# A change to a kernel

A Trainium2 kernel in Tile. Each change is traced through the code before it is run; then its result is given, and at the end why.

## The inputs

The reference program's inputs, by name, type and shape:

~~~text
L0_attn_x: float32 [8, 1024, 256]
L0_attn_W_kv_down: float32 [256, 128]
L0_attn_W_k_up: float32 [128, 256]
L0_attn_W_v_up: float32 [128, 256]
L0_attn_W_q: float32 [256, 256]
L0_attn_W_q_rope: float32 [256, 32]
L0_attn_W_k_rope: float32 [128, 32]
L0_attn_W_o: float32 [256, 256]
L0_ffn_wqkv: float32 [2, 256, 1536]
L0_ffn_q_scale: float32 [2, 64]
L0_ffn_k_scale: float32 [2, 64]
L0_ffn_wo: float32 [2, 512, 256]
L0_ffn_ln_g: float32 [2, 256]
L0_ffn_ln_b: float32 [2, 256]
L0_ffn_w1: float32 [2, 256, 1364]
L0_ffn_b1: float32 [2, 1364]
L0_ffn_w2: float32 [2, 682, 256]
L0_ffn_b2: float32 [2, 256]
~~~

## The kernel

This version passes the check below. Parts that the changes do not touch are left out, as marked.

~~~python
import itertools
import math
from contextlib import ExitStack
import numpy as np
import concourse.bass as bass
import concourse.tile as tile
from concourse import mybir
from concourse._compat import with_exitstack
from concourse.masks import make_identity
F32 = mybir.dt.float32
AF = mybir.ActivationFunctionType
ALU = mybir.AluOpType
AX = mybir.AxisListType
PSUM = bass.MemoryType.PSUM
P = 128
D = 256
T = 1024
NT = T // P
# ... lines 19 to 21 left out
NH, HD, DR = 16, 16, 32
NPAIR = NH // 2
KD = HD + DR
VW = HD + 1
SCALE = 1.0 / math.sqrt(HD + DR)
QS = -SCALE
LOW, HIGH = 1e-30, 1e10
TURN = 1e17
DEPTH, HEADS, DH, WINDOW = 2, 8, 64, 128
INNER = HEADS * DH
HID = int(D * 4 * 2 / 3)
HCH = [(i, min(P, HID - i)) for i in range(0, HID, P)]
NHC = len(HCH)
CH = 512
NCH = T // CH
class Evacuate:
    def __init__(self, nc, pattern):
        self.nc, self.pattern, self.n = nc, pattern, 0
    def __call__(self, out, in_):
# ... lines 41 to 44 left out
        else:
            self.nc.scalar.copy(out, in_)
# ... lines 47 to 74 left out
):
    nc = tc.nc
    B = x.shape[0]
    const = ctx.enter_context(tc.tile_pool(name="const", bufs=1))
    dram = ctx.enter_context(tc.tile_pool(name="dram", bufs=1, space=bass.MemoryType.DRAM))
    ident = const.tile([P, P], F32, name="ident")
    make_identity(nc, ident)
    half = const.tile([P, 16], F32, name="half")
    nc.gpsimd.memset(half, -0.5)
    x2d = [dram.tile([P, NT, D], F32, tag=f"x2d{b}", name=f"x2d{b}") for b in range(B)]
# ... lines 85 to 88 left out
    def norm_some(xt, n, dst, off, wide, tag, small, psum, evac, b):
# ... lines 90 to 92 left out
            nc.vector.bn_stats(st, xt[:, t, :])
            nc.vector.bn_aggr(mv[:, t, :], st)
        ve = small.tile([P, n], F32, tag="ve", name=f"ve{b}")
        nc.vector.tensor_scalar(ve, mv[:, :, 1], EPS, None, ALU.add)
        rstd = small.tile([P, n], F32, tag="rstd", name=f"rstd{b}")
        rsqrt(rstd, ve, n)
        for g in range(n // 4):
            xn = wide.tile([P, 4, D], F32, tag=tag, name=f"xn{b}_{g}")
            for i in range(4):
                t = 4 * g + i
                nc.vector.tensor_scalar(
                    xn[:, i, :], xt[:, t, :], mv[:, t, 0:1], rstd[:, t : t + 1], ALU.subtract, ALU.mult
                )
            for c in range(2):
                ps = psum.tile([P, 512], F32, tag="mm", name=f"psn{b}_{g}_{c}")
                for i in range(4):
                    nc.tensor.transpose(ps[:, i * P : (i + 1) * P], xn[:, i, c * P : (c + 1) * P], ident)
                evac(dst[:, c, off + g * 512 : off + (g + 1) * 512], ps)
    def mla(ctx: ExitStack, verdict):
        wp = ctx.enter_context(tc.tile_pool(name="w_mla", bufs=1))
        p1 = ctx.enter_context(tc.tile_pool(name="p1", bufs=1))
        even = ctx.enter_context(tc.tile_pool(name="even", bufs=1))
        xp = ctx.enter_context(tc.tile_pool(name="x_mla", bufs=3))
        odd = ctx.enter_context(tc.tile_pool(name="odd", bufs=1))
        late = ctx.enter_context(tc.tile_pool(name="late", bufs=1))
        small = ctx.enter_context(tc.tile_pool(name="small1", bufs=2))
        pscore = ctx.enter_context(tc.tile_pool(name="pscore", bufs=2, space=PSUM))
        pacc = ctx.enter_context(tc.tile_pool(name="pacc", bufs=1, space=PSUM))
        psum = ctx.enter_context(tc.tile_pool(name="psum1", bufs=2, space=PSUM))
        of = (even, odd)
        on_v, on_a = Evacuate(nc, "v"), Evacuate(nc, "a")
        HALF = [slice(n * 512, (n + 1) * 512) for n in range(2)]
        def load_x(b):
            xt = xp.tile([P, NT, D], F32, tag="x", name=f"x{b}")
            for g in range(2):
                nc.sync.dma_start(
                    xt[:, 4 * g : 4 * g + 4, :],
# ... lines 130 to 135 stand in the diff
        wqrope = wp.tile([P, 2, DR], F32, name="wqrope")
        wkrope = wp.tile([P, DR], F32, name="wkrope")
        nc.scalar.dma_start(wqrope, W_q_rope.rearrange("(c p) d -> p c d", p=P))
        nc.scalar.dma_start(wkrope, W_k_rope)
        tab = wp.tile([P, 2, T], F32, name="tab")
        nc.scalar.dma_start(tab, rope_tab)
        wqnat = wp.tile([P, 2, D], F32, name="wqnat")
        nc.sync.dma_start(wqnat, W_q.rearrange("(c p) d -> p c d", p=P))
        wknat = wp.tile([P, D], F32, name="wknat")
        nc.sync.dma_start(wknat, W_k_up)
        wv = wp.tile([P, D], F32, name="wv")
        nc.sync.dma_start(wv, W_v_up)
        wout = late.tile([P, 2, D], F32, name="wout")
        nc.sync.dma_start(wout, W_o.rearrange("(c p) d -> p c d", p=P))
        wqr = wp.tile([P, 2, P], F32, name="wqr")
        wkr = wp.tile([P, 1, P], F32, name="wkr")
        HR = DR // 2
        for dst, src, plain in ((wqr, wqrope, (1, 1, 0, 0)), (wkr, wkrope.unsqueeze(1), (1, 0, 1, 0))):
            for n, same in enumerate(plain):
                for a in range(2):
# ... lines 156 to 172 stand in the diff
            nc.gpsimd.memset(t[:, :, : NH * VW].rearrange("p t (h d) -> p t h d", d=VW)[..., HD:], 1.0)
            nc.gpsimd.memset(t[:, :, NH * VW :], 1.0)
            vs.append(t)
        ers = [late.tile([P, 1280 + 2048 * c], F32, name=f"er{c}") for c in range(2)]
        most = wp.tile([P, B * 12], F32, name="most")
        least = wp.tile([P, B * 12], F32, name="least")
# ... lines 179 to 184 stand in the diff
                b = self.b
                if part == 0:
                    if n == 0:
                        self.found = []
                    self.mv = small.tile([P, 4, 2], F32, tag="mv", name=f"mv{b}_{n}")
                mv = self.mv
                st = small.tile([P, 2, 6], F32, tag="bnst", name=f"bnst{b}_{n}_{part}")
                for i in range(2):
                    nc.vector.bn_stats(st[:, i], self.x[:, 4 * n + 2 * part + i, :])
                for i in range(2):
                    nc.vector.bn_aggr(mv[:, 2 * part + i, :], st[:, i])
                if part == 0:
                    return
                ve = small.tile([P, 4], F32, tag="ve", name=f"ve{b}_{n}")
                nc.vector.tensor_scalar(ve, mv[:, :, 1], EPS, None, ALU.add)
                rstd = small.tile([P, 4], F32, tag="rstd", name=f"rstd{b}_{n}")
                rsqrt(rstd, ve, 4)
                self.found.append((mv, rstd))
            def normalise(self, n, part):
                mv, rstd = self.found[n]
                if part == 0:
                    if n == 0:
                        self.xn = []
                    self.xn.append(p1.tile([P, 4, D], F32, tag="xn", name=f"xn{self.b}_{n}", bufs=3))
                xn = self.xn[n]
                for i in (2 * part, 2 * part + 1):
                    nc.vector.tensor_scalar(
                        xn[:, i, :], self.x[:, 4 * n + i, :], mv[:, i, 0:1], rstd[:, i : i + 1],
                        ALU.subtract, ALU.mult,
                    )
            def turn(self, n):
                if n == 0:
                    self.xnT = p1.tile([P, 2, T], F32, tag="xnT", name=f"xnT{self.b}")
# ... lines 218 to 269 stand in the diff
                )
# ... lines 271 to 284 stand in the diff
                if q0 == kb * P:
                    nc.gpsimd.affine_select(
                        out=er[:, :P], in_=er[:, :P], pattern=[[1, P]],
                        compare_op=ALU.is_ge, fill=0.0, base=0, channel_multiplier=-1,
                    )
            def start(self):
                b = self.b
# ... lines 292 to 338 stand in the diff
                    self.onat[:, 4 * c : 4 * c + 4, 4 * g : 4 * g + 4, :], ps[:, :, :, :HD],
# ... lines 340 to 400 stand in the diff
        line, done = [], []
        with tc.manual_schedule(engines={E.PE, E.DVE, E.Activation, E.Pool}):
            for b in range(B + 1):
                for step in range(len(units) if b < B else 9):
# ... lines 405 to 425 stand in the diff
        nc.vector.tensor_scalar(ok[:, 1, :], least, 1 / TURN, None, ALU.is_ge)
        verdict.add(ok.rearrange("p m n -> p (m n)"), "turn")
    ST = CH // P
    NF = HID // P
    FULL = NF * P
    REST = HID - FULL
    def local(ctx: ExitStack, verdict):
        wa = ctx.enter_context(tc.tile_pool(name="w_att", bufs=1))
        small = ctx.enter_context(tc.tile_pool(name="small3", bufs=4))
        px = ctx.enter_context(tc.tile_pool(name="l_x", bufs=3))
        pxT = ctx.enter_context(tc.tile_pool(name="l_xT", bufs=2))
        p1 = ctx.enter_context(tc.tile_pool(name="l1", bufs=1))
        p2 = ctx.enter_context(tc.tile_pool(name="l2", bufs=2))
        ppair = [ctx.enter_context(tc.tile_pool(name="pair0", bufs=1, space=PSUM))]
        psum = ctx.enter_context(tc.tile_pool(name="psum3", bufs=3, space=PSUM))
        ppair.append(ctx.enter_context(tc.tile_pool(name="pair1", bufs=1, space=PSUM)))
        pacc = ctx.enter_context(tc.tile_pool(name="pacc3", bufs=1, space=PSUM))
        evac = Evacuate(nc, "a")
        ones = p1.tile([P, 32], F32, name="ones_l")
        nc.gpsimd.memset(ones, 1.0)
        rest_hid = p1.tile([P, CH], F32, name="rest_hid")
        nc.gpsimd.memset(rest_hid, 0.0)
        nc.gpsimd.memset(rest_hid[32:64], 1.0)
        stats = p1.tile([P, 2, B * DEPTH * NT], F32, name="stats")
        xs = [dram.tile([P, NT, D], F32, tag=f"xs{b}", name=f"xs{b}") for b in range(B)]
        ys = [dram.tile([T + 1, D], F32, tag=f"y{i}", name=f"y{i}") for i in range(3)]
        zero = p1.tile([1, P], F32, name="zero")
        nc.gpsimd.memset(zero, 0.0)
        for y in ys:
            nc.sync.dma_start(y[0:1, P:], zero)
        H = DH // 2
        def load_attention(l):
            w = {}
            w["qkv"] = wa.tile([P, 2, 3 * INNER], F32, tag="qkv", name=f"l_qkv{l}")
            nc.sync.dma_start(w["qkv"], wqkv[l].rearrange("(c p) e -> p c e", p=P))
            for name, src in (("cos", xpos_cos), ("sin", xpos_sin)):
# ... lines 462 to 464 left out
                for i, sc_ in enumerate((q_scale, k_scale)):
# ... lines 466 to 470 left out
                nc.vector.tensor_tensor(
                    w[name], w[name], f.unsqueeze(1).to_broadcast([P, NT, 2, DH]), ALU.mult
                )
            return w
        def load_o(l):
            w = wa.tile([P, 4, D], F32, tag="o", name=f"l_o{l}")
# ... lines 477 to 484 left out
        def load_mlp(l):
# ... lines 486 to 488 left out
            w["2"] = wa.tile([P, NF + 1, D], F32, tag="2", name=f"l_2{l}")
# ... lines 490 to 508 left out
            with nc.allow_non_contiguous_dma(reason="columns of biases, once"):
# ... lines 510 to 521 left out
        def load_x2(b, n):
            xt = p1.tile([P, ST, D], F32, tag="x2", name=f"x2_{b}_{n}")
            nc.sync.dma_start(xt, x2d[b][:, ST * n : ST * n + ST])
            return xt
        def statistics(t, key):
# ... lines 527 to 532 left out
            nc.vector.tensor_scalar(ve, mv[:, :, 1], EPS, None, ALU.add)
# ... lines 534 to 536 left out
        def normalise(t, found):
            mv, rstd = found
            for i in range(ST):
                nc.vector.tensor_scalar(
                    t[:, i, :], t[:, i, :], mv[:, i, 0:1], rstd[:, i : i + 1], ALU.subtract, ALU.mult
                )
        def turn(dst, off, t, key, w=None):
            for c in range(2):
                ps = psum.tile([P, CH], F32, tag="mm", name=f"pst{key}_{c}")
                for i in range(ST):
                    nc.tensor.transpose(ps[:, i * P : (i + 1) * P], t[:, i, c * P : (c + 1) * P], ident)
                if w is None:
                    evac(dst[:, c, off : off + CH], ps)
                else:
                    nc.scalar.activation(
                        dst[:, c, off : off + CH], ps, AF.Identity, scale=w["gain"][:, c : c + 1],
                        bias=w["shift"][:, c : c + 1],
                    )
        def stream(b, l):
            xs_ = px.tile([P, NT, D], F32, tag="xs", name=f"xs{b}_{l}")
            parts = [slice(ST * n, ST * n + ST) for n in range(NCH)]
            for part in parts:
                nc.sync.dma_start(xs_[:, part], (xs if l else x2d)[b][:, part])
            yield
            if l == 0:
                found = [statistics(xs_[:, part], f"s{b}_{n}") for n, part in enumerate(parts)]
            yield
            if l == 0:
                for part, f in zip(parts, found):
                    normalise(xs_[:, part], f)
            yield
            xT = pxT.tile([P, 2, T + 1], F32, tag="xT", name=f"xT{b}_{l}")
            nc.gpsimd.memset(xT[:, 1, 0:1], 0.0)
            for n in range(NCH):
                turn(xT, 1 + n * CH, xs_[:, parts[n]], f"s{b}_{l}_{n}")
                yield xs_, xT
        qT = p1.tile([P, 4, T], F32, name="qT")
        pairs = [pool.tile([P, 4, 2 * P], F32, name=f"pair{i}") for i, pool in enumerate(ppair)]
# ... lines 575 to 577 left out
        class Pass:
            def __init__(self, n, l, b, w, x_, xT):
                self.n, self.l, self.b, self.w, self.x_, self.xT = n, l, b, w, x_, xT
                self.y = ys[n % 3]
                self.hs, self.rot, self.vs, self.kTs, self.pts, self.oTs = {}, {}, {}, {}, {}, {}
# ... lines 583 to 586 left out
            def qk(self, i):
# ... lines 588 to 599 left out
                nc.vector.tensor_tensor(t1, qk, A[:, i].unsqueeze(2).to_broadcast([P, 2, HEADS, DH]), ALU.mult)
                t2 = p1.tile([P, 2, HEADS, DH], F32, tag="t2", name=f"t2{key}")
                for lo, hi in ((0, H), (H, 0)):
                    nc.vector.tensor_tensor(
                        t2[:, :, :, lo : lo + H], qk[:, :, :, hi : hi + H],
                        S[:, i, :, lo : lo + H].unsqueeze(2).to_broadcast([P, 2, HEADS, H]), ALU.mult,
                    )
                ss = small.tile([P, 2, HEADS], F32, tag="ss", name=f"ss{key}")
                nc.vector.tensor_reduce(ss, sq, AX.X, ALU.add)
# ... lines 609 to 611 left out
                nc.gpsimd.tensor_tensor(t1, t1, t2, ALU.add)
                nc.gpsimd.tensor_tensor(t1, t1, rn.unsqueeze(3).to_broadcast([P, 2, HEADS, DH]), ALU.mult)
                self.rot[i] = t1
            def v(self, i):
                key = self.key(i)
                pv = psum.tile([P, INNER], F32, tag="mm", name=f"pv{key}")
# ... lines 618 to 623 left out
            def transposes(self, i):
                key = self.key(i)
                self.kTs[i] = p1.tile([P, 4, P], F32, tag="kT", name=f"kT{key}", bufs=2)
                r = self.rot.pop(i)
                for n, dst in ((0, qT[:, :, i * P : (i + 1) * P]), (1, self.kTs[i])):
                    ps = psum.tile([P, 4, P], F32, tag="mm", name=f"psq{key}_{n}")
                    flat = r[:, n].rearrange("p h d -> p (h d)")
                    for c in range(4):
                        nc.tensor.transpose(ps[:, c, :], flat[:, c * P : (c + 1) * P], ident)
                    evac(dst, ps)
            def scores(self, i):
                n = 2 if i + 1 < NT else 1
                kT = self.kTs.pop(i)
                self.pts[i] = []
                for g in range(2):
                    key = f"{self.key(i)}_{g}"
                    flat = next(turns)
                    for c in range(2):
                        for j in range(2):
                            rows = slice(64 * j, 64 * j + DH)
                            for t in range(4):
                                keys = slice(32 * t, 32 * t + 32)
                                q0, q1 = 32 * t, min(32 * t + 32 + P, n * P)
                                nc.tensor.matmul(
                                    flat[keys, 2 * j + c, q0:q1], kT[rows, 2 * g + c, keys],
                                    qT[rows, 2 * g + c, i * P + q0 : i * P + q1], start=True, stop=True,
                                )
                    pt = p1.tile([P, 4, 2 * P], F32, tag="pt", name=f"pt{key}", bufs=5)
                    nc.scalar.activation(pt[:, :, : n * P], flat[:, :, : n * P], AF.Exp, scale=-1.0)
                    nc.gpsimd.affine_select(
                        out=pt[:, :, :P], in_=pt[:, :, :P], pattern=[[0, 4], [1, P]],
                        compare_op=ALU.is_ge, fill=0.0, base=0, channel_multiplier=-1,
                    )
                    if n == 2:
                        nc.gpsimd.affine_select(
                            out=pt[:, :, P:], in_=pt[:, :, P:], pattern=[[0, 4], [-1, P]],
                            compare_op=ALU.is_ge, fill=0.0, base=0, channel_multiplier=1,
                        )
                    self.pts[i].append(pt)
            def values(self, i):
                key, vs, pts, oTs = self.key(i), self.vs, self.pts, self.oTs
                blocks = [(i - 1, P)] if i else []
                blocks.append((i, 0))
                o = pacc.tile([P, 2, 2, P], F32, tag="acc", name=f"o{key}")
                s = psum.tile([P, 2, P], F32, tag="mm", name=f"s{key}")
                for g in range(2):
                    for a in range(3):
                        for m, off in blocks:
                            for j in range(4):
                                h = 4 * g + j
                                rows = slice(32 * j, 32 * j + 32)
                                if a < 2:
                                    left = vs[m][:, h * DH + a * 32 : h * DH + a * 32 + 32]
                                nc.tensor.matmul(
                                    o[rows, g, a, :] if a < 2 else s[rows, g, :],
                                    left if a < 2 else ones,
                                    pts[m][g][:, 2 * (j % 2) + j // 2, off : off + P],
                                    start=(m == blocks[0][0]), stop=(m == i),
                                )
                rs = p2.tile([P, 2, P], F32, tag="lrs", name=f"rs{key}")
                nc.vector.reciprocal(rs, s)
                if i % 2 == 0:
                    oTs[i // 2] = p2.tile([P, 4, 2 * P], F32, tag="oT", name=f"oT{key}")
                at = self.n * NT + i
                nc.vector.tensor_reduce(stats[:, 1, at : at + 1], s, AX.XY, ALU.add)
                nc.vector.tensor_tensor(
                    oTs[i // 2][:, :, (i % 2) * P : (i % 2 + 1) * P].rearrange("p (g a) q -> p g a q", g=2),
                    o, rs.unsqueeze(2).to_broadcast([P, 2, 2, P]), ALU.mult,
                )
                nc.vector.tensor_reduce(stats[:, 0, at : at + 1], rs, AX.XY, ALU.add)
                if i:
                    del vs[i - 1], pts[i - 1]
            def output(self, n):
                oT = self.oTs.pop(n)
                x_, y, key = self.x_, self.y, f"{self.b}_{self.l}"
                two = slice(2 * n, 2 * n + 2)
                ps = psum.tile([P, 2, D], F32, tag="mm", name=f"psw{key}_{n}")
                for i in range(2):
                    for c in range(4):
                        nc.tensor.matmul(
                            ps[:, i, :], oT[:, c, i * P : (i + 1) * P], self.w["o"][:, c, :],
                            start=(c == 0), stop=(c == 3),
                        )
                nc.vector.tensor_tensor(x_[:, two], ps, x_[:, two], ALU.add)
                rows = slice(2 * n * P, (2 * n + 2) * P)
                nc.sync.dma_start(y[rows, :P].rearrange("(t p) d -> p t d", p=P), x_[:, two, :P])
                rows = slice(2 * n * P + 1, (2 * n + 2) * P + 1)
                nc.sync.dma_start(y[rows, P:].rearrange("(t p) d -> p t d", p=P), x_[:, two, P:])
                m, o = divmod(2 * n + 2, ST)
                if o == 0:
                    self.hs[m - 1] = p2.tile([P, ST, D], F32, tag="h", name=f"h{key}_{m - 1}")
                    rows = slice((m - 1) * CH, m * CH)
# ... lines 716 to 733 left out
        def mlp():
# ... lines 735 to 741 left out
            for k, (q, n) in enumerate(chunks):
# ... lines 743 to 746 left out
                    ps = psum.tile([P, CH], F32, tag="mm", name=f"ag{key}_{i}")
# ... lines 748 to 773 left out
                for g in range(ST // 2):
                    two = slice(ST * n + 2 * g, ST * n + 2 * g + 2)
                    ps = psum.tile([P, 2, D], F32, tag="mm", name=f"psy{key}_{g}")
                    for t in range(2):
                        cols = slice((2 * g + t) * P, (2 * g + t + 1) * P)
# ... lines 779 to 782 left out
                    part = slice(ST * n + 2 * g, ST * n + 2 * g + 2)
                    if l + 1 < DEPTH:
                        nc.sync.dma_start(xs[b][:, part], x_[:, part])
                    else:
                        rows = slice(n * CH + 2 * g * P, n * CH + (2 * g + 2) * P)
# ... lines 788 to 808 left out
        for _ in range(3 + NCH):
# ... lines 810 to 812 left out
        units = mlp()
# ... lines 814 to 820 left out
        with tc.manual_schedule(engines={E.PE, E.DVE, E.Activation, E.Pool}):
            for step in range(windows + LAG):
# ... lines 823 to 830 left out
                late = step < windows and n and i == 0 and b == 0
# ... lines 832 to 860 left out
    def general_mla(ctx: ExitStack):
        wp = ctx.enter_context(tc.tile_pool(name="w_mla", bufs=1))
        xp = ctx.enter_context(tc.tile_pool(name="x_mla", bufs=2))
        p1 = ctx.enter_context(tc.tile_pool(name="p1", bufs=1))
        p2 = ctx.enter_context(tc.tile_pool(name="p2", bufs=2))
        small = ctx.enter_context(tc.tile_pool(name="small1", bufs=4))
        psum = ctx.enter_context(tc.tile_pool(name="psum1", bufs=3, space=PSUM))
# ... lines 868 to 877 left out
        wkvd = wp.tile([P, 2, P], F32, name="wkvd")
# ... lines 879 to 883 left out
        wq = wp.tile([P, 2, NPAIR, P], F32, name="wq")
        wk = wp.tile([P, NPAIR, P], F32, name="wk")
# ... lines 886 to 888 left out
        with nc.allow_non_contiguous_dma(reason="weights, once"):
            for c in range(2):
                rows = slice(c * P, (c + 1) * P)
# ... lines 892 to 914 left out
        wv = wp.tile([P, D], F32, name="wv")
        nc.sync.dma_start(wv, W_v_up)
        wout = wp.tile([P, 2, D], F32, name="wout")
        nc.sync.dma_start(wout, W_o.rearrange("(c p) d -> p c d", p=P))
        mask = wp.tile([P, T], F32, name="mask")
# ... lines 920 to 924 left out
        def rope(dst, wa, wb, rhs, scale, name):
            k = len(rhs)
            for n in range(2):
                cols = slice(n * 512, (n + 1) * 512)
                parts = []
                for w, tab, s in ((wa, cosT, "a"), (wb, sinT, "b")):
                    ps = psum.tile([P, 512], F32, tag="mm", name=f"ps{name}{s}{n}")
# ... lines 932 to 937 left out
        for b in range(B):
            xnT = p2.tile([P, 2, T], F32, tag="xnT", name=f"xnT{b}")
            norm_transposed(xt, xnT, 0, p2, "xn", small, psum, evac, f"a{b}")
            ckvT = p2.tile([P, T], F32, tag="ckvT", name=f"ckvT{b}")
            for n in range(2):
                cols = slice(n * 512, (n + 1) * 512)
                ps = psum.tile([P, 512], F32, tag="mm", name=f"psc{b}_{n}")
# ... lines 945 to 947 left out
            rq = p2.tile([P, T], F32, tag="rq", name=f"rq{b}")
            rope(rq, [wqa[:, 0, :], wqa[:, 1, :]], [wqb[:, 0, :], wqb[:, 1, :]],
                 [xnT[:, 0, :], xnT[:, 1, :]], QS, f"q{b}_")
            rk = p2.tile([P, T], F32, tag="rk", name=f"rk{b}")
# ... lines 952 to 954 left out
                ps = psum.tile([P, 512], F32, tag="mm", name=f"psv{b}_{g}")
# ... lines 956 to 963 left out
            for pr in range(NPAIR):
                qp = p2.tile([P, T], F32, tag="qp", name=f"qp{b}_{pr}")
                kp = p2.tile([P, T], F32, tag="kp", name=f"kp{b}_{pr}")
                for n in range(2):
                    cols = slice(n * 512, (n + 1) * 512)
                    ps = psum.tile([P, 512], F32, tag="mm", name=f"psk{b}_{pr}_{n}")
                    nc.tensor.matmul(ps, wk[:, pr, :], ckvT[:, cols], start=True, stop=True)
                    nc.vector.tensor_tensor(kp[:, cols], ps, rk[:, cols], ALU.add)
                    ps = psum.tile([P, 512], F32, tag="mm", name=f"psq{b}_{pr}_{n}")
# ... lines 973 to 977 left out
                acc = psum.tile([P, NT, 2, HD], F32, tag="acc", name=f"acc{b}_{pr}", bufs=1)
                sums = small.tile([P, NT, 2], F32, tag="sums", name=f"sums{b}_{pr}")
                for qt in range(NT):
                    nk = (qt + 1) * P
                    scs = []
                    for j in range(2):
                        rows = slice(64 * j, 64 * j + KD)
                        sc = psum.tile([P, T], F32, tag="big", name=f"sc{b}_{pr}_{qt}_{j}", bufs=2)
# ... lines 986 to 991 left out
                    for j, sc in enumerate(scs):
                        h = 2 * pr + j
                        key = f"{b}_{h}_{qt}"
                        pt = p2.tile([P, T], F32, tag="p", name=f"p{key}", bufs=3)
# ... lines 996 to 1006 left out
                            ps = psum.tile([P, 512], F32, tag="mm", name=f"pst{key}_{g0}")
# ... lines 1008 to 1025 left out
            for t in range(NT):
                ps = psum.tile([P, 512], F32, tag="mm", name=f"pso{b}_{t}")
                for c in range(2):
                    nc.tensor.transpose(ps[:, c * P : (c + 1) * P], onat[:, t, c * P : (c + 1) * P], ident)
                oT = p2.tile([P, 2, P], F32, tag="oT", name=f"oT{b}_{t}")
                evac(oT.rearrange("p c t -> p (c t)"), ps[:, :D])
                ps = psum.tile([P, 512], F32, tag="mm", name=f"psx{b}_{t}")
# ... lines 1033 to 1086 left out
    def general_local(ctx: ExitStack):
        p1 = ctx.enter_context(tc.tile_pool(name="f1", bufs=1))
        p2 = ctx.enter_context(tc.tile_pool(name="f2", bufs=2))
        p3 = ctx.enter_context(tc.tile_pool(name="f3", bufs=3))
        small = ctx.enter_context(tc.tile_pool(name="small2", bufs=4))
        psum = ctx.enter_context(tc.tile_pool(name="psum2", bufs=3, space=PSUM))
        evac = Evacuate(nc, "va")
        mask = p1.tile([P, 2, WINDOW], F32, name="mask2")
# ... lines 1095 to 1115 left out
        def window(l, b, w, xT, before):
# ... lines 1117 to 1126 left out
            pv = psum.tile([P, INNER], F32, tag="mm", name=f"pv{key}")
# ... lines 1128 to 1154 left out
            for i, pool in ((0, p2), (1, p3)):
                ps = psum.tile([P, 4, P], F32, tag="mm", name=f"psq{key}_{i}")
                flat = rot[:, i].rearrange("p h d -> p (h d)")
# ... lines 1158 to 1166 left out
            acc = psum.tile([P, HEADS, DH], F32, tag="acc", name=f"acc{key}", bufs=1)
            sums = small.tile([P, HEADS], F32, tag="wsums", name=f"sums{key}")
            for g in range(2):
                sc = psum.tile([P, 4, 2, WINDOW], F32, tag="big", name=f"sc{key}_{g}", bufs=2)
# ... lines 1171 to 1189 left out
                    ps = psum.tile([P, 4, P], F32, tag="mm", name=f"pst{key}_{g}_{i0}")
# ... lines 1191 to 1210 left out
                oT = p1.tile([P, 4, CH], F32, tag="oT", name=f"oT{b}_{l}_{n}")
                for i in range(CH // P):
                    kv, o = window(l, b, n * (CH // P) + i, xT, kv)
                    ps = psum.tile([P, 4, P], F32, tag="mm", name=f"pso{b}_{l}_{n}_{i}")
# ... lines 1215 to 1219 left out
                    ps = psum.tile([P, CH], F32, tag="mm", name=f"psw{b}_{l}_{n}_{m}")
# ... lines 1221 to 1233 left out
                mu = psum.tile([P, CH], F32, tag="mm", name=f"mu{key}")
# ... lines 1235 to 1241 left out
                var = psum.tile([P, 4], F32, tag="mm", name=f"var{key}")
# ... lines 1243 to 1255 left out
                rb = psum.tile([P, CH], F32, tag="mm", name=f"rb{key}")
# ... lines 1257 to 1278 left out
                    ps = psum.tile([P, CH], F32, tag="mm", name=f"psy{key}_{o}")
# ... lines 1280 to 1296 left out
                ps = psum.tile([P, 2, D], F32, tag="mm", name=f"psf{b}_{g}")
# ... lines 1298 to 1337 left out
    with tc.tile_pool(name="psum_v", bufs=1, space=PSUM) as psum:
        ps = psum.tile([1, 1], F32, name="psbad")
        nc.tensor.matmul(ps, bad, column, start=True, stop=True)
        nc.vector.tensor_copy(count, ps)
    taken = nc.values_load(count[0:1, 0:1], min_val=0, max_val=P)
    with tc.If(taken > 0):
        with ExitStack() as one:
            general_mla(one)
        with ExitStack() as weights:
# ... lines 1347 to 1349 left out
            with tc.tile_pool(name="rawtables", bufs=1) as tmp:
# ... lines 1351 to 1368 left out
    scale = base[None, :] ** ((t.astype(np.float64) - T // 2) / (WINDOW // 2))[:, None]
# ... lines 1370 to 1373 left out
    for tab in (c2, s2):
# ... lines 1375 to 1384 left out
def _build(inputs):
    import concourse.bacc as bacc
    nc = bacc.Bacc("TRN2", target_bir_lowering=False, num_devices=1)
    arrays, args = {}, []
    for name, a in [(n, inputs[n]) for n in _INS] + list(_tables().items()):
        a = np.ascontiguousarray(a)
        arrays[f"in_{name}_dram"] = a
        args.append(
            nc.dram_tensor(f"in_{name}_dram", a.shape, mybir.dt.from_np(a.dtype), kind="ExternalInput").ap()
# ... lines 1394 to 1404 left out
~~~

## The check

Each version is built for the chip and then run in the instruction-level simulator with its race detector on. The run must end, and the outputs must be finite and agree with the reference within bounds. A version can fail by a data race, a semaphore race, a deadlock, NaN or inf, wrong values, a read of memory that it has not written, or a refusal by the build. The simulator fills memory that was never written with NaN and refuses most reads of bytes that still belong to an earlier tile. Tile gives a tile its slot at its first write; tiles of one tag take their slots in the order in which the code first writes them, while other ready work may be reordered; a deadlock over slots is found when the kernel is built.

## Change 1, to the kernel above

~~~diff
--- before.py
+++ after.py
@@ -130,6 +130,12 @@
                     x[b, g * 512 : (g + 1) * 512].rearrange("(t p) d -> p t d", p=P),
                 )
             return xt
+        QUARTER = [slice(32 * n, 32 * n + 32) for n in range(4)]
+        def times(out, w, rhs, start, stop):
+            for four in QUARTER:
+                nc.tensor.matmul(out[four], w[:, four], rhs, start=start, stop=stop)
+        def flip(out, t):
+            nc.tensor.transpose(out, t, ident)
         first = load_x(0)
         wkvd = wp.tile([P, 2, P], F32, name="wkvd")
         nc.scalar.dma_start(wkvd, W_kv_down.rearrange("(c p) d -> p c d", p=P))
@@ -156,17 +162,21 @@
                     lo = (a if same else 1 - a) * HR
                     nc.scalar.copy(dst[:, :, n * DR + a * HR : n * DR + a * HR + HR], src[:, :, lo : lo + HR])
         wq = wp.tile([P, 2, 2, 4, 2, HD], F32, name="wq")
-        wk = wp.tile([P, 2, 2, 4, 2, HD], F32, name="wk")
-        nc.gpsimd.memset(wk, 0.0)
+        wk = wp.tile([P, 2, 4, 2, HD], F32, name="wk")
+        mask = wp.tile([P, 2], F32, name="mask")
+        for e in range(2):
+            nc.vector.tensor_reduce(
+                mask[:, e : e + 1], ident.rearrange("p (r e d) -> p r e d", e=2, d=HD)[:, :, e, :], AX.XY, ALU.add
+            )
         for m in range(2):
             for e in range(2):
                 cols = slice(128 * m + 64 * e, 128 * m + 64 * e + 64)
                 nc.scalar.copy(
                     wq[:, :, m, :, e, :], wqnat[:, :, cols].rearrange("p c (r d) -> p c r d", d=HD)
                 )
-                nc.scalar.copy(wk[:, m, e, :, e, :], wknat[:, cols].rearrange("p (r d) -> p r d", d=HD))
+                nc.scalar.copy(wk[:, m, :, e, :], wknat[:, cols].rearrange("p (r d) -> p r d", d=HD))
         wq = wq.rearrange("p c m r e d -> p c m (r e d)")
-        wk = wk.rearrange("p m e r f d -> p (m e) (r f d)")
+        wk = wk.rearrange("p m r e d -> p m (r e d)")
         vs = []
         for i in range(2):
             t = of[i].tile([P, NT, NH * VW + 32 - VW], F32, name=f"v{i}")
@@ -179,6 +189,7 @@
         class Batch:
             def __init__(self, b):
                 self.b = b
+                self.sums = {}
             def load(self):
                 self.x = load_x(self.b) if self.b else first
             def statistics(self, n, part):
@@ -218,52 +229,56 @@
                 for c in range(2):
                     ps = psum.tile([P, 512], F32, tag="mm", name=f"psn{self.b}_{n}_{c}")
                     for i in range(4):
-                        nc.tensor.transpose(
-                            ps[:, i * P : (i + 1) * P], self.xn[n][:, i, c * P : (c + 1) * P], ident
-                        )
+                        flip(ps[:, i * P : (i + 1) * P], self.xn[n][:, i, c * P : (c + 1) * P])
                     on_a(self.xnT[:, c, HALF[n]], ps)
-            def dense(self, name, ws, rhs, n):
-                ps = psum.tile([P, 512], F32, tag="mm", name=f"{name}{self.b}_{n}")
-                for c, w in enumerate(ws):
-                    nc.tensor.matmul(ps, w, rhs[c][:, HALF[n]], start=(c == 0), stop=(c == len(ws) - 1))
-                return ps
-            def down(self, n):
-                if n == 0:
+            def dense(self, name, ws, rhs, n, c):
+                if c == 0:
+                    self.sums[name, n] = psum.tile([P, 512], F32, tag="mm", name=f"{name}{self.b}_{n}")
+                ps = self.sums[name, n]
+                times(ps, ws[c], rhs[c][:, HALF[n]], c == 0, c == len(ws) - 1)
+                return self.sums.pop((name, n)) if c == len(ws) - 1 else None
+            def down(self, n, c):
+                if n == c == 0:
                     self.xnc = [self.xnT[:, 0, :], self.xnT[:, 1, :]]
                     self.ckvT = p1.tile([P, T], F32, tag="ckvT", name=f"ckvT{self.b}")
-                on_a(self.ckvT[:, HALF[n]], self.dense("psc", [wkvd[:, 0, :], wkvd[:, 1, :]], self.xnc, n))
-            def rope_q(self, n):
-                if n == 0:
+                ps = self.dense("psc", [wkvd[:, 0, :], wkvd[:, 1, :]], self.xnc, n, c)
+                if ps is not None:
+                    on_a(self.ckvT[:, HALF[n]], ps)
+            def rope_q(self, n, c):
+                if n == c == 0:
                     self.rq = p1.tile([P, T], F32, tag="rq", name=f"rq{self.b}")
-                ps = self.dense("psrq", [wqr[:, 0, :], wqr[:, 1, :]], self.xnc, n)
-                nc.vector.tensor_tensor(self.rq[:, HALF[n]], ps, tab[:, 0, HALF[n]], ALU.mult)
+                ps = self.dense("psrq", [wqr[:, 0, :], wqr[:, 1, :]], self.xnc, n, c)
+                if ps is not None:
+                    nc.vector.tensor_tensor(self.rq[:, HALF[n]], ps, tab[:, 0, HALF[n]], ALU.mult)
             def rope_k(self, n):
                 if n == 0:
                     self.rk = p1.tile([P, T], F32, tag="rk", name=f"rk{self.b}")
-                ps = self.dense("psrk", [wkr[:, 0, :]], [self.ckvT], n)
+                ps = self.dense("psrk", [wkr[:, 0, :]], [self.ckvT], n, 0)
                 nc.vector.tensor_tensor(self.rk[:, HALF[n]], ps, tab[:, 1, HALF[n]], ALU.mult)
-            def query(self, m, n):
-                if m == n == 0:
+            def query(self, m, n, c):
+                if m == 0 and n == 1 and c == 0:
                     self.q = of[self.b % 2].tile([P, 2, T], F32, tag="q", name=f"q{self.b}")
-                on_a(
-                    self.q[:, m, HALF[n]],
-                    self.dense(f"psq{m}_", [wq[:, 0, m, :], wq[:, 1, m, :]], self.xnc, n),
-                )
-            def keys(self, g):
-                if g == 0:
-                    self.k = []
-                k = of[self.b % 2].tile([P, T], F32, tag=f"k{g}", name=f"k{self.b}_{g}")
-                for n in range(2):
-                    on_a(k[:, HALF[n]], self.dense(f"psk{g}_", [wk[:, g, :]], [self.ckvT], n))
-                self.k.append(k)
+                ps = self.dense(f"psq{m}_", [wq[:, 0, m, :], wq[:, 1, m, :]], self.xnc, n, c)
+                if ps is not None:
+                    on_a(self.q[:, m, HALF[n]], ps)
+            def keys(self, m, n):
+                if n == 0:
+                    if m == 0:
+                        self.k = []
+                    for e in range(2):
+                        g = 2 * m + e
+                        self.k.append(of[self.b % 2].tile([P, T], F32, tag=f"k{g}", name=f"k{self.b}_{g}"))
+                ps = self.dense(f"psk{m}_", [wk[:, m, :]], [self.ckvT], n, 0)
+                for e in range(2):
+                    nc.scalar.activation(
+                        self.k[2 * m + e][:, HALF[n]], ps, AF.Identity, scale=mask[:, e : e + 1]
+                    )
             def value(self, g):
                 self.v = vs[self.b % 2]
                 ps = psum.tile([P, 512], F32, tag="mm", name=f"psv{self.b}_{g}")
                 for i in range(2):
                     t = 2 * g + i
-                    nc.tensor.matmul(
-                        ps[:, i * D : (i + 1) * D], self.ckvT[:, t * P : (t + 1) * P], wv, start=True, stop=True
-                    )
+                    times(ps[:, i * D : (i + 1) * D], self.ckvT[:, t * P : (t + 1) * P], wv, True, True)
                 on_v(
                     self.v[:, 2 * g : 2 * g + 2, : NH * VW].rearrange("p a (h d) -> p a h d", h=NH)[..., :HD],
                     ps.rearrange("p (a h d) -> p a h d", a=2, h=NH),
@@ -271,14 +286,16 @@
             def block(self, c, kb):
                 q0 = max(c * 512, kb * P)
                 w = (c + 1) * 512 - q0
-                at = sum(min(512, (c + 1) * 512 - i * P) for i in range(kb))
+                at = 0
+                for i in list(range(4 * c + 1)) + [4 * c + 1, 4 * c + 3, 4 * c + 2]:
+                    if i == kb:
+                        break
+                    at += (c + 1) * 512 - max(c * 512, i * P)
                 return q0, w, ers[c][:, at : at + w]
             def rotary(self, c, kb):
                 q0, w, er = self.block(c, kb)
                 ps = psum.tile([P, 512], F32, tag="mm", name=f"psR{self.b}_{c}_{kb}")
-                nc.tensor.matmul(
-                    ps[:, :w], self.rk[:, kb * P : (kb + 1) * P], self.rq[:, q0 : q0 + w], start=True, stop=True
-                )
+                times(ps[:, :w], self.rk[:, kb * P : (kb + 1) * P], self.rq[:, q0 : q0 + w], True, True)
                 n = 12 * self.b + 8 * (1 - c) + kb
                 nc.scalar.activation(er, ps[:, :w], AF.Exp, scale=SCALE, accum_out=most[:, n : n + 1])
                 nc.vector.tensor_reduce(least[:, n : n + 1], er, AX.X, ALU.min)
@@ -292,47 +309,57 @@
                 self.onat = late.tile([P, NT, NH, HD], F32, tag="onat", name=f"onat{b}")
                 self.rs = small.tile([P, NT, NH], F32, tag="rs", name=f"rs{b}")
                 self.acc = {}
-            def scores(self, c, g, kb):
-                q0, w, _ = self.block(c, kb)
-                pts = []
-                for i in range(2):
-                    key = f"{self.b}_{c}_{g}_{kb}_{i}"
-                    sc = pscore.tile([P, 2, 512], F32, tag="sc", name=f"sc{key}")
-                    for j in range(2):
-                        rows = slice(64 * i + 32 * j, 64 * i + 32 * j + 32)
+            def scores(self, key, parts):
+                two = [pscore.tile([P, 2, 512], F32, tag="sc", name=f"sc{self.b}_{key}_{i}") for i in range(2)]
+                lo = 0
+                for c, g, kb in parts:
+                    q0, w, _ = self.block(c, kb)
+                    for n in range(4):
+                        rows = slice(32 * n, 32 * n + 32)
                         nc.tensor.matmul(
-                            sc[:, j, :w], self.k[g][rows, kb * P : (kb + 1) * P],
+                            two[n // 2][:, n % 2, lo : lo + w], self.k[g][rows, kb * P : (kb + 1) * P],
                             self.q[rows, g // 2, q0 : q0 + w], start=True, stop=True,
                         )
-                    pts.append((sc, late.tile([P, 2, 512], F32, tag="pt", name=f"pt{key}", bufs=6)))
-                for sc, pt in pts:
-                    nc.scalar.activation(pt[:, :, :w], sc[:, :, :w], AF.Exp, scale=SCALE)
-                return [pt for _, pt in pts]
-            def turned(self, c, g, kb, pts):
+                    lo += w
+                pts = []
+                for i, sc in enumerate(two):
+                    pt = late.tile([P, 2, 512], F32, tag="pt", name=f"pt{self.b}_{key}_{i}", bufs=6)
+                    nc.scalar.activation(pt, sc, AF.Exp, scale=SCALE)
+                    pts.append(pt)
+                return pts
+            def turned(self, parts, pts):
+                c, g, kb = parts[0]
                 _, w, er = self.block(c, kb)
+                if len(parts) == 2 and parts[1][1] == g:
+                    er = ers[c][:, sum(512 for i in range(4 * c + 1)) :][:, :512]
+                    w = 512
                 er = er.unsqueeze(1)
                 for pt in pts:
-                    nc.vector.tensor_tensor(pt[:, :, :w], pt[:, :, :w], er.to_broadcast([P, 2, w]), ALU.mult)
-            def values(self, c, g, kb, pts):
-                q0, w, _ = self.block(c, kb)
-                if kb == 0:
-                    self.acc[g] = pacc.tile([P, 512], F32, tag=f"acc{g % 2}", name=f"acc{self.b}_{c}_{g}")
-                for n in range(4):
-                    h = 4 * g + n
-                    nc.tensor.matmul(
-                        self.acc[g][32 * n : 32 * n + 32, q0 - c * 512 :], self.v[:, kb, h * VW : h * VW + 32],
-                        pts[n // 2][:, n % 2, :w], start=(kb == 0), stop=(kb == 4 * c + 3),
-                    )
-                if kb == 4 * c + 3:
-                    oT = late.tile([P, 512], F32, tag="oaT", name=f"oaT{self.b}_{c}_{g}", bufs=2)
-                    on_a(oT, self.acc.pop(g))
-                    return oT
+                    t = pt.rearrange("p j (s w) -> p (j s) w", w=w)
+                    nc.vector.tensor_tensor(t, t, er.to_broadcast([P, 1024 // w, w]), ALU.mult)
+            def values(self, parts, pts):
+                lo, ended = 0, []
+                for c, g, kb in parts:
+                    q0, w, _ = self.block(c, kb)
+                    if kb == 0:
+                        self.acc[g] = pacc.tile([P, 512], F32, tag=f"acc{g % 2}", name=f"acc{self.b}_{c}_{g}")
+                    for n in range(4):
+                        h = 4 * g + n
+                        nc.tensor.matmul(
+                            self.acc[g][32 * n : 32 * n + 32, q0 - c * 512 :],
+                            self.v[:, kb, h * VW : h * VW + 32], pts[n // 2][:, n % 2, lo : lo + w],
+                            start=(kb == 0), stop=(kb == 4 * c + 3),
+                        )
+                    lo += w
+                    if kb == 4 * c + 3:
+                        oT = late.tile([P, 512], F32, tag="oaT", name=f"oaT{self.b}_{c}_{g}", bufs=2)
+                        on_a(oT, self.acc.pop(g))
+                        ended.append((c, g, oT))
+                return ended
             def finished(self, c, g, oT):
                 ps = psum.tile([P, 4, 4, 32], F32, tag="mm", name=f"pst{self.b}_{c}_{g}")
                 for i in range(4):
-                    nc.tensor.transpose(
-                        ps[:, i].rearrange("p h d -> p (h d)"), oT[:, i * P : (i + 1) * P], ident
-                    )
+                    flip(ps[:, i].rearrange("p h d -> p (h d)"), oT[:, i * P : (i + 1) * P])
                 r = self.rs[:, 4 * c : 4 * c + 4, 4 * g : 4 * g + 4]
                 nc.vector.reciprocal(r, ps[:, :, :, HD])
                 nc.vector.tensor_tensor(
@@ -340,61 +367,81 @@
                     r.unsqueeze(3).to_broadcast([P, 4, 4, HD]), ALU.mult,
                 )
             def out_turn(self, t):
-                if t == 0:
-                    self.oTs = {}
+                if t == 4:
+                    self.oTs, self.adds = {}, {}
+                elif t == 0:
                     verdict(self.rs.rearrange("p t h -> p (t h)"), f"a{self.b}")
                 ps = psum.tile([P, 4, P], F32, tag="mm", name=f"pso{self.b}_{t}")
                 for i in range(4):
                     flat = self.onat[:, t + i // 2].rearrange("p h d -> p (h d)")
-                    nc.tensor.transpose(ps[:, i, :], flat[:, (i % 2) * P : (i % 2 + 1) * P], ident)
+                    flip(ps[:, i, :], flat[:, (i % 2) * P : (i % 2 + 1) * P])
                 self.oTs[t] = late.tile([P, 4, P], F32, tag="oT", name=f"oT{self.b}_{t}", bufs=2)
                 on_a(self.oTs[t], ps)
-            def out_add(self, t):
-                oT = self.oTs.pop(t)
-                ps = psum.tile([P, 2, D], F32, tag="mm", name=f"psx{self.b}_{t}")
-                for i in range(2):
-                    for c in range(2):
-                        nc.tensor.matmul(
-                            ps[:, i], oT[:, 2 * i + c, :], wout[:, c, :], start=(c == 0), stop=(c == 1)
-                        )
-                two = slice(t, t + 2)
-                nc.vector.tensor_tensor(self.x[:, two, :], ps, self.x[:, two, :], ALU.add)
-                nc.sync.dma_start(x2d[self.b][:, two], self.x[:, two, :])
+            def out_add(self, t, i):
+                if i == 0:
+                    self.adds[t] = psum.tile([P, 2, D], F32, tag="mm", name=f"psx{self.b}_{t}")
+                ps = self.adds[t]
+                for c in range(2):
+                    times(ps[:, i], self.oTs[t][:, 2 * i + c, :], wout[:, c, :], c == 0, c == 1)
+                if i == 1:
+                    del self.oTs[t], self.adds[t]
+                    two = slice(t, t + 2)
+                    nc.vector.tensor_tensor(self.x[:, two, :], ps, self.x[:, two, :], ALU.add)
+                    nc.sync.dma_start(x2d[self.b][:, two], self.x[:, two, :])
         beside = {}
         def at(step, who, name, *args):
             beside.setdefault(step, []).append((who, name, args))
-        for i in range(4):
-            at(i, 0, "rotary", 0, i)
-            at(4 + i, -1, "out_turn", 2 * i)
-            at(5 + i, -1, "out_add", 2 * i)
-        at(0, 1, "load")
-        for n in range(2):
-            for part in range(2):
-                at(9 + 2 * n + part, 1, "statistics", n, part)
-                at(12 + 2 * n + part, 1, "normalise", n, part)
-            at(16 + 2 * n, 1, "turn", n)
-            at(17 + 2 * n, 1, "down", n)
-            at(20 + n, 1, "rope_q", n)
-            for m in range(2):
-                at(22 + 2 * m + n, 1, "query", m, n)
-            at(30 + n, 1, "rope_k", n)
-        for i in range(4):
-            at(26 + i, 1, "keys", i)
-            at(40 + i, 1, "value", i)
-        for i in range(8):
-            at(32 + i, 1, "rotary", 1, i)
+        for step, who, *what in (
+            (0, 1, "load"), (0, 0, "query", 1, 1, 0), (0, 0, "query", 1, 1, 1),
+            (1, 0, "value", 2),
+            (2, 0, "keys", 1, 0),
+            (3, 0, "keys", 1, 1), (3, 1, "statistics", 0, 0),
+            (4, -1, "out_turn", 0), (4, 0, "query", 0, 0, 0), (4, 1, "statistics", 0, 1),
+            (5, 0, "query", 0, 0, 1), (5, -1, "out_turn", 2), (5, 1, "statistics", 1, 0),
+            (6, -1, "out_add", 0, 0), (6, -1, "out_add", 0, 1),
+            (7, -1, "out_add", 2, 0), (7, 1, "statistics", 1, 1),
+            (8, -1, "out_add", 2, 1), (8, 0, "value", 3),
+            (9, 0, "query", 1, 0, 0), (9, 1, "normalise", 0, 0),
+            (10, 0, "query", 1, 0, 1), (10, 0, "rotary", 0, 3), (10, 1, "normalise", 0, 1),
+            (11, 0, "rotary", 0, 0),
+            (12, 0, "rotary", 0, 2), (12, 1, "turn", 0), (12, 1, "normalise", 1, 0),
+            (13, 1, "down", 0, 0), (13, 1, "normalise", 1, 1),
+            (14, 1, "down", 0, 1),
+            (15, 0, "rotary", 0, 1),
+            (16, 1, "turn", 1),
+            (17, 1, "down", 1, 0),
+            (18, 1, "down", 1, 1), (18, 1, "rope_q", 0, 0),
+            (19, 1, "rope_q", 0, 1),
+            (20, 1, "rope_q", 1, 0), (20, 1, "rope_k", 0),
+            (21, 1, "rope_q", 1, 1),
+            (22, 1, "rope_k", 1), (22, 1, "query", 0, 1, 0),
+            (23, 1, "query", 0, 1, 1),
+            (24, 1, "keys", 0, 0), (24, 1, "value", 0),
+            (25, 1, "value", 1),
+            (26, 1, "keys", 0, 1),
+            (27, 1, "rotary", 1, 0),
+            (28, 1, "rotary", 1, 1),
+            (29, 1, "rotary", 1, 2), (29, 1, "rotary", 1, 7),
+            (30, 0, "out_turn", 4), (30, 1, "rotary", 1, 3),
+            (31, 1, "rotary", 1, 6), (31, 0, "out_add", 4, 0),
+            (32, 0, "out_add", 4, 1), (32, 0, "out_turn", 6),
+            (33, 1, "rotary", 1, 4),
+            (34, 1, "rotary", 1, 5), (34, 0, "out_add", 6, 0),
+            (35, 0, "out_add", 6, 1),
+        ):
+            at(step, who, *what)
         batches = [Batch(b) for b in range(B)]
         def do(b, step, only=(-1, 0, 1)):
             for who, name, args in beside.get(step, []):
                 if who in only and 0 <= b + who < B:
                     getattr(batches[b + who], name)(*args)
-        units = [
-            (c, 2 * pair + i, kb)
-            for c in (1, 0)
-            for pair in range(2)
-            for kb in range(4 * c + 4)
-            for i in range(2)
-        ]
+        units = []
+        for c in (1, 0):
+            for g in (0, 2):
+                k0 = 4 * c
+                units += [[(c, i, kb)] for kb in range(k0 + 1) for i in (g, g + 1)]
+                units.append([(c, g, k0 + 2), (c, g + 1, k0 + 2)])
+                units += [[(c, i, k0 + 1), (c, i, k0 + 3)] for i in (g, g + 1)]
         for step in range(len(units)):
             do(-1, step)
         E = mybir.EngineType
@@ -405,21 +452,18 @@
                     if b < B:
                         if step == 0:
                             batches[b].start()
-                        line.append((batches[b], units[step], batches[b].scores(*units[step])))
+                        line.append((batches[b], units[step], batches[b].scores(step, units[step])))
                     if len(line) > 1 or b == B:
                         for bt, unit, pts in line[-2 : -1] if b < B else line[-1:] if step == 0 else []:
-                            bt.turned(*unit, pts)
-                    if len(line) > 2 or b == B:
-                        if line:
-                            bt, unit, pts = line.pop(0)
-                            oT = bt.values(*unit, pts)
-                        else:
-                            oT = None
-                        if done:
-                            bt0, args = done.pop(0)
-                            bt0.finished(*args)
-                        if oT is not None:
-                            done.append((bt, (unit[0], unit[1], oT)))
+                            bt.turned(unit, pts)
+                    ended = []
+                    if len(line) > 2 or b == B and line:
+                        bt, unit, pts = line.pop(0)
+                        ended = [(bt, e) for e in bt.values(unit, pts)]
+                    if done:
+                        bt, e = done.pop(0)
+                        bt.finished(*e)
+                    done += ended
                     do(b, step)
         ok = small.tile([P, 2, B * 12], F32, tag="okr", name="okr", bufs=1)
         nc.vector.tensor_scalar(ok[:, 0, :], most, TURN, None, ALU.is_le)
~~~

### Trace

1. The hunks in order.
 - Helpers `QUARTER`, `times`, `flip`: matmuls split into four 32-column stationary pieces.
 - `wk` loses its zero half; new `mask` [P,2].
 - `self.sums` added; `dense`, `down`, `rope_q`, `query` split by `c`; `keys` per `m,n`; `value` through `times`.
 - `block` reorders the `ers` offsets.
 - `scores`, `turned`, `values` take lists of parts; tags `sc`, `pt`, `acc0/1`, `oaT`.
 - `out_turn`, `out_add` split; the schedule table, `units` and the drain loop are rewritten.

2. `times`: `nc.tensor.matmul(out[four], w[:, four], rhs, ...)`. Column 32n of `w` gives output row 32n, so the four pieces make the old product. Could four `start=True` in one bank spoil each other? Each covers its own quadrant, and the Trainium skill's PSUM page gives the zero region as bank × quadrants written. In `value` and `out_add`, i=0 has finished before i=1 starts in the same bank; only bits are cleared, not data. Different column tiles may share a bank.

3. `wk`: [P,2,4,2,16]; the copies for m,e write `wk[:, m, :, e, :]`, so all 256 columns are written and the lost memset is not needed. Row 32r+16e+d of `psk{m}` is head 8m+4e+r. Does `mask` select it? `mask[:, e]` sums the identity over r,d for fixed e, giving 1 exactly where (p//16)%2 == e. Thus `k[2m+e]` is zero on the other half, as before. The input view is [P,4,16] with AX.XY, output [P,1], F32 on DVE. The activation takes a [P,1] scale from SBUF and a PSUM input, which ScalarE allows.

4. Units. For c=1, a pair of g has ten singles (kb 0..4), one pair at kb 6 and two (5,7) units: 13; both pairs 26. For c=0: 2+1+2=5, both 10. Total 36, steps 0..35; the table ends at 35. Widths: kb 5, 6, 7 give 384, 256, 128, so 256+256 and 384+128 are both 512. Every `sc` column is therefore written before the full-width `Exp`.

5. `ers`: the order 0..4c, 4c+1, 4c+3, 4c+2 for c=1 gives kb 5 at 2560, kb 7 at 2944, kb 6 at 3072, ending at 3328 = the tile width. For c=0 the end is 1280. `turned` for (5,7) takes 2560..3071: kb 5, then kb 7, matching `lo`. For kb 6, w=256 and (j s)=4 repeats `er` four times, matching g and g+1. Singles have s=1.

6. `scores` banks: `two[n // 2][:, n % 2, ...]` gives row tile n its own bank. Does the second part put another row tile there? No: n is the same, and the widths stay inside 512. `values`: start at kb 0 covers all 512 columns; the order ends ...,4,6,5,7 and the stop falls on kb 7. The evacuation follows it. `acc0` is reused for g=2 at its kb 0 unit, after the pop at g=0's end.

7. Data moved into the batch's own steps, with `do` at the end of a step. q half 1, m=0: query steps 22,23 of the previous block; it allocates `self.q` first, as its condition (m=0, n=1, c=0) says. q m=1 half 1: step 0, first read by scores at step 13. q m=0 half 0: steps 4,5, read at 26. q m=1 half 0: steps 9,10, read at 31. k0,k1: 24 and 26 before the block; k2,k3: 2,3, read at 13. v tiles 4,5 at step 1: kb 4 is used by values at step 10. v 6,7 at step 8: kb 6 used at step 12.

8. Single-slot tiles overwritten too soon? xnT of b: last read step 10; b+1's `turn` at 12. ckvT: last read step 8; new `down` begins at 13. rq: rotary(0,1) at 15; new write at 19. rk: 15 against 20. `ers[1]`: unit 25 is turned at step 26, before the rewrite from 27. `ers[0]`: the previous batch's unit 35 is turned at step 0, before the write at 10; this batch's writes at 10, 11, 12, 15 precede the read at 27. kb 7 and 6 are filled at 29 and 31. All twelve `most`/`least` columns per batch are filled.

9. onat: the previous batch reads it last at step 5 (`out_turn` 2). This batch's first `finished` is unit 11, values at 13, finished at 14. `out_turn` 4 at step 30 needs c=1 g=3: unit 25, values 27, finished 28. `out_turn` 0 at the next block's step 4 needs unit 35: values at step 1, finished at 2. In the drain block, step 0 turns unit 35 and runs values 34, step 1 values 35, step 2 finishes; the last `out_add` is step 8, inside the nine steps. `out_turn(4)` creates `oTs` and `adds` before any other use.

10. Slots under manual order: tag `mm` has two. Does a held `dense` tile starve others? Held over 4→5, 7→8, 9→10, 17→18, 18→19, 22→23, 34→35 with nothing between. Over 13→14 one `pst` intervenes; over 20→21 only `psrk`; over 31→32 one `pst`. Never two others, so even strict rotation finds a slot. `pt`: six slots, three units in flight, and the oldest is popped before the next scores. `sc`: both tiles wait only on the previous `Exp`, earlier in program order. `oT`: two slots, at most two live. `x`: batches b-1, b, b+1 fill three; b-2 ended at step 8 of block b-1. `mv`, `rstd`: two per batch, consumed by step 13.

11. The prologue `do(-1, step)` runs who=1 work for batch 0 outside the manual order; `down`, `rope_q` and the rotary follow their inputs in code, so the dependencies are the usual ones. PSUM pools stay at 4+2+2=8 banks. The SBUF request shrinks with `wk`.

12. Weighing: no fault found. The riskiest access is the early reuse of the single xnT/ckvT while the batch still needs them; `(12, 1, "turn", 0)` after `(10, 0, "query", 1, 0, 1)` closes it, with `(13, 1, "down", 0, 0)` after `(8, 0, "value", 3)`. The forecast is a pass.

Verdict before the run: it passes the check (chance of passing: 88 in 100).

### Result

The version passed the check.

## Why change 1 passed

A near version deadlocked:

~~~text
DeadlockException: Deadlock detected!
Tile x3_3092 (needed by I-3093, InstDMACopy from kernel.py::128) is waiting for a slot of tag 'x' of pool 'x_mla' (bufs=3); all of that tag's slots are held by x0_107, x1_456, x2_1710.
Tile pso0_2_1927 (needed by I-1928, InstMatmult from kernel.py::139) is waiting for a slot of tag 'mm' of pool 'psum1' (bufs=2); all of that tag's slots are held by psq0_1_0_1888, psx0_0_1918.
If the tiles on a line above must be live at the same time, raise bufs= for their tag or give some of them another tag.
  line 1447, in kernel: nc, arrays = _build(inputs)
  line 1442, in _build: with tile.TileContext(nc) as tc:
~~~

From that version to this one:

~~~diff
--- before.py
+++ after.py
@@ -136,6 +136,5 @@
                 nc.tensor.matmul(out[four], w[:, four], rhs, start=start, stop=stop)
         def flip(out, t):
-            for four in QUARTER:
-                nc.tensor.transpose(out[four], t[:, four], ident)
+            nc.tensor.transpose(out, t, ident)
         first = load_x(0)
         wkvd = wp.tile([P, 2, P], F32, name="wkvd")
@@ -399,6 +398,6 @@
             (3, 0, "keys", 1, 1), (3, 1, "statistics", 0, 0),
             (4, -1, "out_turn", 0), (4, 0, "query", 0, 0, 0), (4, 1, "statistics", 0, 1),
-            (5, -1, "out_add", 0, 0), (5, -1, "out_turn", 2), (5, 1, "statistics", 1, 0),
-            (6, -1, "out_add", 0, 1), (6, 0, "query", 0, 0, 1),
+            (5, 0, "query", 0, 0, 1), (5, -1, "out_turn", 2), (5, 1, "statistics", 1, 0),
+            (6, -1, "out_add", 0, 0), (6, -1, "out_add", 0, 1),
             (7, -1, "out_add", 2, 0), (7, 1, "statistics", 1, 1),
             (8, -1, "out_add", 2, 1), (8, 0, "value", 3),
@@ -425,8 +424,8 @@
             (29, 1, "rotary", 1, 2), (29, 1, "rotary", 1, 7),
             (30, 0, "out_turn", 4), (30, 1, "rotary", 1, 3),
-            (31, 0, "out_add", 4, 0), (31, 1, "rotary", 1, 6),
+            (31, 1, "rotary", 1, 6), (31, 0, "out_add", 4, 0),
             (32, 0, "out_add", 4, 1), (32, 0, "out_turn", 6),
             (33, 1, "rotary", 1, 4),
-            (34, 0, "out_add", 6, 0), (34, 1, "rotary", 1, 5),
+            (34, 1, "rotary", 1, 5), (34, 0, "out_add", 6, 0),
             (35, 0, "out_add", 6, 1),
         ):
~~~

The tightest place is tag `mm` of pool `psum1`, with two slots. This change splits `dense` and `out_add`, so a `psq` or `psx` tile stays open between calls, and its reader on another engine comes only after the last half.

The near version opened two at once. At step 4, `(4, 0, "query", 0, 0, 0)` opened psq0_1_0. At step 5, `(5, -1, "out_add", 0, 0)` opened psx0_0, and then `(5, -1, "out_turn", 2)` asked for pso0_2. Both closing calls, `"out_add", 0, 1` and `"query", 0, 0, 1`, stood at step 6, behind that request in the hand-ordered PE stream. The message says exactly this: pso0_2_1927 waits, psq0_1_0_1888 and psx0_0_1918 hold. The line about x3 follows from it: x0 is held until batch 0's `out_add` calls run.

Here `(5, 0, "query", 0, 0, 1)` comes first at step 5 and closes psq0_1_0, and both halves of `out_add` 0 stand at step 6. At most one `mm` tile is open while another is requested. The deciding rule, two slots given in code order, comes from the code and the stated slot behaviour. The reorders at steps 31 and 34 are not named by the message; its line 139 is the transpose inside `flip`, but only as the request that waits, while the slots are held by other tiles. None of these edits was run alone.

On a chip. No chip run of this version is shown, and a pass in the simulator leaves that open.

The trace in hindsight. Step 10 decided it: it listed every held `dense` and `out_add` tile and counted the other `mm` tiles between opening and closing. Its list recounts correctly: one `pst` inside 13→14 and 31→32, one `psrk` inside 20→21, none in the others. The 36 units, the 3328 and 1280 widths of `ers`, the read and write steps, and the 8 PSUM banks also agree with the code. Step 12 named the reuse of xnT and ckvT as the riskiest access; the near run shows that the `mm` slots were the place that broke. The pass settles the order of slots in this table for the builder.

To carry over. When a change splits an accumulation into calls at different steps of a hand-ordered schedule, list for each step the PSUM tiles of that tag still open, and check that each new request finds a slot before the closing calls behind it.
